# A change to a kernel

A Trainium2 kernel in raw Bass. Each change is traced through the code before it is run; then its result is given, and at the end why.

## The inputs

From the reference program:

~~~python
kernel_name = 'mk_gnn_resnorm_d1_gnn_r8_8547be'
_drawn_inputs = setup_inputs
def setup_inputs(seed: int=0):
    np.random.seed(seed)
    _w = jnp.asarray
    def _rec_inputs():
        import jax
        import jax.numpy as jnp
        _gk = jax.random.key(seed)
        x = -0.0001006 + 1 * jax.random.normal(jax.random.fold_in(_gk, 1), (12500, 96), jnp.float32)
        _s = jax.random.randint(jax.random.fold_in(_gk, 2), (200000,), 0, 12500, jnp.int32)
        _d = jax.random.randint(jax.random.fold_in(_gk, 3), (200000,), 0, 12500, jnp.int32)
        _loop = jnp.arange(12500, dtype=jnp.int32)
        src = jnp.concatenate([_s, _d, _loop])
        dst = jnp.concatenate([_d, _s, _loop])
        _o = jnp.argsort(dst, stable=True)
        src = src[_o]
        dst = dst[_o]
        edge_attr_96 = 5.93493e-05 + 1.00006 * jax.random.normal(jax.random.fold_in(_gk, 11), (412500, 96), jnp.float32)
        return (x, src, dst, edge_attr_96)
    x, src, dst, edge_attr_96 = _rec_inputs()
    def _L0_gnn_setup():
        import jax, jax.numpy as jnp
        import numpy as np
        N_NODES = 6250
        N_EDGES = 100000
        IN_DIM = 96
        NUM_HEADS = 8
        HEAD_DIM = IN_DIM // NUM_HEADS
        key = jax.random.key(seed)
        ks = jax.random.split(key, 11)
        s = 1.0 / np.sqrt(IN_DIM)
        return {'x': jax.random.normal(ks[0], (N_NODES, IN_DIM), dtype=jnp.float32), 'edge_index': jax.random.randint(ks[1], (2, N_EDGES), 0, N_NODES, dtype=jnp.int64), 'edge_attr': jax.random.normal(ks[2], (N_EDGES, IN_DIM), dtype=jnp.float32), 'Wq': jax.random.normal(ks[3], (IN_DIM, IN_DIM), dtype=jnp.float32) * s, 'bq': jax.random.normal(ks[4], (IN_DIM,), dtype=jnp.float32) * s, 'Wk': jax.random.normal(ks[5], (IN_DIM, IN_DIM), dtype=jnp.float32) * s, 'bk': jax.random.normal(ks[6], (IN_DIM,), dtype=jnp.float32) * s, 'We': jax.random.normal(ks[7], (IN_DIM, IN_DIM), dtype=jnp.float32) * s, 'be': jax.random.normal(ks[8], (IN_DIM,), dtype=jnp.float32) * s, 'Wv': jax.random.normal(ks[9], (IN_DIM, IN_DIM), dtype=jnp.float32) * s, 'bv': jax.random.normal(ks[10], (IN_DIM,), dtype=jnp.float32) * s}
    _L0_gnn_all = _L0_gnn_setup()
    _L0_gnn_in = {k: v for k, v in _L0_gnn_all.items() if k in ('Wq', 'bq', 'Wk', 'bk', 'We', 'be', 'Wv', 'bv')}
    del _L0_gnn_all
    return {'x': x, 'src': src, 'dst': dst, 'edge_attr_96': edge_attr_96, 'L0_gnn_Wq': _L0_gnn_in['Wq'], 'L0_gnn_bq': _L0_gnn_in['bq'], 'L0_gnn_Wk': _L0_gnn_in['Wk'], 'L0_gnn_bk': _L0_gnn_in['bk'], 'L0_gnn_We': _L0_gnn_in['We'], 'L0_gnn_be': _L0_gnn_in['be'], 'L0_gnn_Wv': _L0_gnn_in['Wv'], 'L0_gnn_bv': _L0_gnn_in['bv']}
def setup_inputs(seed=0):
    import zlib
    import numpy as np
    out = dict(_drawn_inputs(seed))
    spreads = {}
    factors = {}
    for name, (base, spread) in spreads.items():
        noise = np.random.default_rng([zlib.crc32(name.encode()), seed]).standard_normal(out[name].shape)
        drawn = base * np.exp(spread * noise) if base else spread * noise
        out[name] = jnp.asarray(drawn.astype(out[name].dtype))
    for name, factor in factors.items():
        out[name] = (out[name] * factor).astype(out[name].dtype)
    return out
~~~

## The kernel

This version passes the check below. Parts that the changes do not touch are left out, as marked.

~~~python
from contextlib import ExitStack
import concourse.bass as bass
from concourse import mybir
ALU = mybir.AluOpType
ACT = mybir.ActivationFunctionType
AX_X = mybir.AxisListType.X
F32 = mybir.dt.float32
BF16 = mybir.dt.bfloat16
I32 = mybir.dt.int32
I16 = mybir.dt.int16
U8 = mybir.dt.uint8
P = 128
HEADS = 8
G = 4
CHUNK = P * G
WIN = 32
WIN_SHIFT = 5
PARTS = 3
# ... lines 19 to 28 stand in the diff
RING = 16
KV_RING = 16
HALF = 4
EA_RING = 16
EA_GROUP = 4
AHEAD = 8
# ... lines 35 to 38 left out
NP = 125
NP16 = 112
BATCH = 4
NOWHERE = -20000
FAR = 255
def at_least(engine, sem, value):
    if not (isinstance(value, int) and value <= 0):
        engine.wait_ge(sem, value)
def run_steps(engine, step, chunks, lag, round_values=None, lead=0, unroll=RING, ahead=0, first=1):
    rounds = (chunks - 1 - ahead) // unroll
    for s in range(-lead, first * unroll):
        step(s, s % unroll, None)
    with engine.Fori(first, rounds) as i:
        value = None if round_values is None else round_values(i)
        for u in range(unroll):
            step(i * unroll + u, u, None if value is None else value(u))
    for s in range(rounds * unroll, chunks + lag):
        step(s, s % unroll, None)
def run_batches(engine, step, batches, lag, shift=0, unroll=4, ahead=0):
# ... lines 58 to 65 left out
def gnn_kernel(nc, x, src, dst, edge_attr, Wq, bq, Wk, bk, We, be, Wv, bv, out):
    N, D = x.shape
    E = src.shape[0]
    HD = D // HEADS
    DA = D + 1
    DZ = D + HEADS
    C = (E + CHUNK - 1) // CHUNK
    FULL = E // CHUNK
    DUP = C * CHUNK - E
    NQ = 115
    NJ = FULL // NQ
    TILES = N // NP
    N_PAD = (N + WIN + P - 1) // P * P
    QSCALE = float(HD) ** -0.5
    EPS_LN = 1e-5
    assert EA_GROUP == HALF and EA_RING == RING == KV_RING == IDX_RING and AHEAD % HALF == 0 and AHEAD + HALF < RING
    assert NQ * NJ == FULL and FULL == C - 1 and NP * TILES == N
# ... lines 83 to 89 stand in the diff
    off_dram = nc.dram_tensor("offset_by_chunk", (C * CHUNK,), U8)
    base_dram = nc.dram_tensor("chunk_base", (C,), I32)
    extra_dram = nc.dram_tensor("chunk_extra_windows", (C,), I32)
    with ExitStack() as ctx:
        def sb(name, shape, dt=F32):
            return ctx.enter_context(nc.sbuf_tensor(name, shape, dt))
        def sem(name):
            return ctx.enter_context(nc.semaphore(name))
# ... lines 98 to 101 left out
        iota = sb("iota", [P, P])
# ... lines 103 to 106 left out
        ident = sb("ident", [P, P])
        w_kvq = sb("w_kvq", [DA, 3 * D])
        w_e = sb("w_e", [DA, D])
        kv_mem = sb("kv_mem", [P, KV_RING * G * 2 * D])
# ... lines 111 to 124 stand in the diff
        q_out = msg_mem[:, 2 * BATCH * D:2 * BATCH * D + 2 * BATCH * PARTS * D].bitcast(BF16).rearrange(
            "p (u j k d) -> p u j k d", j=BATCH, k=PARTS, d=D)
# ... lines 127 to 130 left out
        dst_end_row = kv_mem[0:1, 12 * BATCH * D:12 * BATCH * D + CHUNK].bitcast(I32)
        dst16_end = kv_mem[0:1, 12 * BATCH * D + CHUNK:12 * BATCH * D + CHUNK * 3 // 2].bitcast(I16)
        dst_end = sb("dst_end", [P, G], I32)
        src_end = sb("src_end", [P, G], I32)
        lohi = sb("lohi", [P, 4, NJ])
        lohi_i = sb("lohi_i", [P, 4, NJ], I32)
        lohi_end = sb("lohi_end", [1, 4])
# ... lines 138 to 142 left out
        rel = sb("rel", [P, C * G], I16)
# ... lines 144 to 147 left out
        q_win = sb("q_win", [SEL_READ, RING, D], BF16)
        src_idx = sb("src_idx", [P, IDX_RING, G], I32)
        eaT = sb("eaT", [DA, DEPTH, CHUNK])
        away = sb("away", [SEL, 2, CHUNK], BF16)
        ohT = sb("ohT", [SEL, MSG_RING, CHUNK], BF16)
# ... lines 153 to 161 left out
        z_inv = sb("z_inv", [P, 2, BATCH, HEADS])
# ... lines 163 to 170 left out
        bank = [ctx.enter_context(nc.psum_tensor(f"bank{i}", [P, 512], F32)) for i in range(8)]
        e_ps = [bank[i][:, 0:G * D] for i in range(DEPTH)]
# ... lines 173 to 182 stand in the diff
        ident_ready = sem("ident_ready")
        ones_ready = sem("ones_ready")
# ... lines 185 to 190 left out
        src_end_in = sem("src_end_in")
# ... lines 192 to 194 left out
        ends_in = sem("ends_in")
# ... lines 196 to 215 left out
        dst16_made = sem("dst16_made")
        dst16_stored = sem("dst16_stored")
        off8_made = sem("off8_made")
# ... lines 219 to 221 left out
        node_id_ready = sem("node_id_ready")
# ... lines 223 to 226 left out
        ea_in = [sem(f"ea_in{i}") for i in range(EA_RING // EA_GROUP)]
        off_b_in = [sem(f"off_b_in{i}") for i in range(RING // HALF)]
        q_win_in = [sem(f"q_win_in{i}") for i in range(RING // HALF)]
        src_copied = sem("src_copied")
        loads_allowed = sem("loads_allowed")
# ... lines 232 to 237 stand in the diff
        kq_done = sem("kq_done")
        kqe_done = sem("kqe_done")
# ... lines 240 to 244 left out
        f_ea_in = sem("f_ea_in")
        f_src_in = sem("f_src_in")
# ... lines 247 to 252 stand in the diff
        f_ohT_built = sem("f_ohT_built")
        f_q_added = sem("f_q_added")
# ... lines 255 to 297 left out
        def landed(engine, sems, c, u, per_load, place=None):
# ... lines 299 to 301 left out
            else:
                place = u if place is None else place
# ... lines 304 to 309 left out
        def taken(engine, sem, value=1):
            engine.wait_ge(sem, value)
            engine.sem_clear(sem)
        f_looked = sem("f_looked")
        def further_pass(engine, chunk, every=None):
            reach = engine.value_load(most[0:1, 0:1], min_val=0, max_val=N // WIN)
            with engine.If(reach > 0):
                with engine.Fori(0, C) as c:
# ... lines 318 to 322 left out
                    engine.sem_inc(f_looked, 1)
        def wait_all(engine, sems):
            for u in range(4):
                engine.wait_ge(sems[u], 32 * ((BATCHES - u + 3) // 4))
        def wait_batch(engine, sems, b, u):
            ring = len(sems)
            engine.wait_ge(sems[u], 32 * (b // ring + 1) if isinstance(b, int) else (b - u) * (32 // ring) + 32)
# ... lines 330 to 332 left out
        def load_edges(engine, s, g):
            count = min(EA_GROUP, C - s) if isinstance(s, int) else EA_GROUP
# ... lines 335 to 355 stand in the diff
        block = ctx.enter_context(nc.Block())
        @block.sync
        def _(sp):
            def store_rows(b, u):
                sp.wait_ge(kv_evac_act, b + 1)
                sp.wait_ge(kv_evac_dve, b + 1)
                for lo, hi in NODE_PARTS:
                    sp.dma_start(kv_t[lo:hi, bass.ds(b * BATCH, BATCH), :], kv_out[lo:hi, u, :, :]).then_inc(kv_stored[u], 16)
# ... lines 364 to 374 left out
            def load_queries(u, base):
                sp.dma_start(q_win[:, u, :], q_dram[bass.ds(base * PARTS, SEL_READ), :]).then_inc(q_win_in[u // HALF], 16)
            def half_round(s, h, bases):
                sp.wait_ge(pe_step, s - HALF)
# ... lines 379 to 403 left out
            lead = AHEAD // HALF
            for s in range(HALF, RING, HALF):
                half_round(s, (s // HALF + lead) % groups, None)
            with sp.Fori(1, rounds) as i:
                for g in range(groups):
                    if g % 2 == 0:
                        bases = load_bases(sp, i * RING + g * HALF + AHEAD)
                    half_round(i * RING + g * HALF, (g + lead) % groups, bases[g % 2 * HALF:g % 2 * HALF + HALF])
            for s in range(rounds * RING, C - AHEAD, HALF):
                half_round(s, (s // HALF + lead) % groups, None)
            sp.wait_ge(most_ready, 1)
            def first_edge_of(c):
                return nc.s_assert_within(c * CHUNK - (c // (C - 1)) * DUP, 0, E - CHUNK,
                                          skip_runtime_bounds_check_because="c is below C")
# ... lines 418 to 426 stand in the diff
                with sp.Fori(0, extra) as j:
                    taken(sp, f_load_go)
                    row = within(base + (j + 1) * WIN)
                    sp.dma_start(q_win[0:SEL, 0, :], q_dram[bass.ds(row * PARTS, SEL), :]).then_inc(f_q_win_in, 16)
                taken(sp, f_chunk_done)
            def load_res(b, u):
                for lo, hi in NODE_PARTS:
                    sp.dma_start(x_res[lo:hi, u, :, :], x_t[lo:hi, bass.ds(b * BATCH, BATCH), :]).then_inc(x_res_in[u], 16)
# ... lines 435 to 439 left out
            def output(b, u):
# ... lines 441 to 443 left out
                if not isinstance(b, int) or b >= 2:
                    v = (u - 2) % OUT_RING
                    sp.wait_ge(y_ready, b - 1)
                    for lo, hi in NODE_PARTS:
                        sp.dma_start(out_t[lo:hi, bass.ds((b - 2) * BATCH, BATCH), :], y[lo:hi, v, :, :]).then_inc(y_stored[v], 16)
# ... lines 449 to 452 left out
        def _(pool):
            nc.gpsimd.iota(iota_i, pattern=[[1, P]], base=0, channel_multiplier=0).then_inc(iota_made, 1)
            nc.gpsimd.iota(part_i[:, :], pattern=[[0, 1]], base=0, channel_multiplier=1).then_inc(iota_made, 1)
            pool.wait_ge(iota_made, 2)
            nc.gpsimd.iota(sel_row_i[:, :], pattern=[[0, 1]], base=0,
                           channel_multiplier=(512 + PARTS - 1) // PARTS).then_inc(iota_made, 1)
            pool.wait_ge(iota_made, 3)
            for j in range(NJ):
                for lo, hi in ((0, NP16), (NP16, NQ)):
# ... lines 462 to 473 stand in the diff
            pool.wait_ge(ones_ready, 1)
            nc.gpsimd.memset(accT[:, N:N_PAD], 0.0).then_inc(acc_zeroed, 1)
            pool.wait_ge(acc_zeroed, 1)
# ... lines 477 to 486 stand in the diff
            pool.wait_ge(src_in, 32 * NJ)
# ... lines 488 to 497 stand in the diff
            pool.wait_ge(range_ready, 1)
            pool.dma_start(base_dram[0:FULL].rearrange("(q j) -> q j", j=NJ), lohi_i[0:NQ, 0, :]).then_inc(range_stored, 16)
            pool.dma_start(extra_dram[0:FULL].rearrange("(q j) -> q j", j=NJ), lohi_i[0:NQ, 3, :]).then_inc(range_stored, 16)
            pool.dma_start(base_dram[FULL:C].rearrange("(a r) -> a r", a=1), lohi_end_i[:, 0:1]).then_inc(range_stored, 16)
            pool.dma_start(extra_dram[FULL:C].rearrange("(a r) -> a r", a=1), lohi_end_i[:, 3:4]).then_inc(range_stored, 16)
            wait_all(pool, kv_stored)
            def step(s, u, _):
                slot = u % KV_RING
                room = max(KV_RING // 2, KV_RING - max(0, s - KV_RING) // 6) if isinstance(s, int) else KV_RING // 2
                at_least(pool, msg_ready, s - room + 1)
# ... lines 508 to 513 left out
                for g in range(G):
                    pool.indirect_dma_start(kv[:, slot, g, :], None, kv_dram[:, :],
                                            bass.IndirectOffsetOnAxis(ap=src_idx[:, u % IDX_RING, g:g + 1], axis=0)
                                            ).then_inc(kv_in[slot], 16)
# ... lines 518 to 542 left out
        def _(pe):
            pe.wait_ge(ident_ready, 1)
            def node_batch(b, u):
                h = u % 2
                if not isinstance(b, int) or b < BATCHES:
                    wait_batch(pe, x_in_landed, b, u)
                    at_least(pe, x_copied, b - 1)
                    for j in range(BATCH):
                        last = nc.tensor.transpose(bank[h][0:D, j * NP:(j + 1) * NP], x_in[0:NP, u, j, :],
                                                   ident[0:NP, 0:NP])
                    last.then_inc(x_turned, 1)
                if not isinstance(b, int) or b >= 1:
# ... lines 555 to 558 left out
                    at_least(pe, kv_evac_act, m - 1)
                    at_least(pe, kv_evac_dve, m - 1)
                    for j in range(BATCH):
                        out_ps = bank[2 + 2 * (1 - h) + j // 2][0:NP, j % 2 * 2 * D:(j % 2 + 1) * 2 * D]
                        last = nc.tensor.matmul(out_ps, xT[:, (m * BATCH + j) * NP:(m * BATCH + j + 1) * NP], w_kvq[:, 0:2 * D],
                                                start=True, stop=True)
                        if j % 2 == 1:
                            last.then_inc(kv_done, 1)
# ... lines 567 to 573 stand in the diff
                j = b - TURN_DST
                if 0 <= j < NJ:
                    pe.wait_ge(dst_float, 1)
                    at_least(pe, rel_made, j)
                    turn(j, dst_nat, bank[6], dst_turned)
                elif NJ <= j < 2 * NJ:
                    pe.wait_ge(src_float, 1)
                    pe.wait_ge(src_made, j - NJ + 1)
                    turn(j - NJ, src_nat, bank[7], src_turned)
            def query_batch(b, u):
                at_least(pe, q_first_off, b - 3)
                for j in range(BATCH):
                    last = nc.tensor.matmul(bank[2 + u][0:NP, j * D:(j + 1) * D], xT[:, (b * BATCH + j) * NP:(b * BATCH + j + 1) * NP],
                                            w_kvq[:, 2 * D:3 * D], start=True, stop=True)
                last.then_inc(q_done, 1)
# ... lines 589 to 593 left out
            pe.wait_ge(q_first_off, BATCHES)
            pe.wait_ge(rel_made, NJ + 1)
            pe.wait_ge(src_made, NJ + 1)
# ... lines 597 to 607 stand in the diff
                        nc.tensor.matmul(e_ps[v][:, g * D:(g + 1) * D], eaT[:, v, g * P:(g + 1) * P],
                                         w_e[:, :], start=True, stop=True)
# ... lines 610 to 625 stand in the diff
                    taken(pe, f_q_win_in, 16)
                    for g in range(G):
# ... lines 628 to 633 stand in the diff
                                            start=True, stop=True)
                last.then_inc(f_e_ready, 1)
# ... lines 636 to 638 left out
                taken(pe, f_msg_ready)
                with pe.Fori(0, extra) as j:
                    taken(pe, f_oh_built)
                    for g in range(G):
                        last = nc.tensor.matmul(sum_ps[1], msg[:, 0, g, :], oh[:, 0, g, :],
                                                start=(g == 0), stop=(g == G - 1))
                    last.then_inc(f_sums_ready, 1)
# ... lines 646 to 652 left out
            def turn_back(b, u):
                h = u % 2
                at_least(pe, y_attended, b - 1)
                for j in range(BATCH):
                    last = nc.tensor.transpose(bank[h][0:NP, j * DZ:(j + 1) * DZ], acc_cols[:, b * BATCH + j, :], ident[0:DZ, 0:DZ])
# ... lines 658 to 661 left out
        def _(act):
# ... lines 663 to 691 left out
            def query_batch(b, u):
# ... lines 693 to 698 left out
                if not isinstance(b, int) or 1 <= b <= BATCHES:
                    act.wait_ge(q_first_off, b)
                    nc.scalar.copy(q_out[0:NP, (u - 1) % 4, :, 1, :], q_rest[0:NP, (u - 1) % 2, :, :]).then_inc(q_second, 1)
                if not isinstance(b, int) or b >= 2:
                    v = (u - 2) % 4
                    act.wait_ge(q_parts_ready, b - 1)
                    for lo, hi in NODE_PARTS:
                        act.dma_start(q_t[lo:hi, bass.ds((b - 2) * BATCH, BATCH), :, :], q_out[lo:hi, v, :, :, :]).then_inc(q_stored[v], 16)
# ... lines 707 to 709 left out
            def step(s, u, _):
                m, t, w = s - 1, s + DEPTH, (u + DEPTH) % RING
                if not isinstance(s, int) or 0 <= m < C:
                    act.wait_ge(score_ready, m + 1)
# ... lines 714 to 719 stand in the diff
                    nc.scalar.activation(away[:, u % 2, :], off_b[0:SEL, w, :], ACT.Abs,
                                         bias=minus_row[0:SEL, 0:1]).then_inc(away_done, 1)
                    act.wait_ge(away_done, t + 1)
                    nc.scalar.activation(ohT[:, w % MSG_RING, :], away[:, u % 2, :], ACT.Relu, bias=1.0, scale=-1.0).then_inc(ohT_built, 1)
                    if isinstance(s, int) and s == -1:
                        nc.scalar.copy(accT[:, N // 2:N], acc_first[:, 0:1].to_broadcast((P, N - N // 2))).then_inc(acc_zeroed, 1)
                if u % IDX_GROUP == 0 and (not isinstance(s, int) or s > 0):
# ... lines 727 to 732 stand in the diff
                taken(act, f_chunk_done_act)
            def sources(c):
                nc.scalar.copy(src_idx[:, 0, :], src_tab[:, bass.ds(c * G, G)]).then_inc(f_src_in, 1)
# ... lines 736 to 740 left out
            def output(b, u):
                if not isinstance(b, int) or 1 <= b <= BATCHES:
                    h = (u - 1) % 2
                    act.wait_ge(var_ready, b)
                    nc.scalar.activation(std[0:NP, h, :], mean_var[0:NP, h, :, 1], ACT.Sqrt, bias=eps[0:NP, 0:1]).then_inc(rooted, 1)
                if not isinstance(b, int) or b >= 2:
                    v = (u - 2) % OUT_RING
                    act.wait_ge(coef_ready, b - 1)
                    for j in range(BATCH):
                        last = nc.scalar.activation(y[0:NP, v, j, :], y[0:NP, v, j, :], ACT.Identity,
                                                    scale=std_inv[0:NP, v % 2, j:j + 1], bias=shift[0:NP, v % 2, j:j + 1])
                    last.then_inc(y_ready, 1)
            run_batches(act, output, BATCHES, 2, 0, OUT_RING)
        @block.vector
        def _(dve):
# ... lines 756 to 771 left out
            rows = dst_nat.rearrange("q (j r) -> q j r", j=NJ)
# ... lines 773 to 791 left out
            def ends():
# ... lines 793 to 796 left out
                dve.wait_ge(src_end_in, 16)
                nc.vector.tensor_copy(src_tab[:, FULL * G:C * G], src_end[:, :]).then_inc(src_made, 1)
            def ranges():
                reduced = 2 * NJ + 2
                dve.wait_ge(range_step, reduced)
                nc.vector.tensor_copy(lohi_i[0:NQ, 0, :], lohi[0:NQ, 0, :]).then_inc(range_step, 1)
                nc.vector.tensor_tensor(lohi_i[0:NQ, 2, :], lohi[0:NQ, 1, :], lohi[0:NQ, 0, :], ALU.subtract).then_inc(range_step, 1)
                nc.vector.tensor_copy(lohi_end_i[:, 0:1], lohi_end[:, 0:1]).then_inc(range_step, 1)
                nc.vector.tensor_tensor(lohi_end_i[:, 2:3], lohi_end[:, 1:2], lohi_end[:, 0:1], ALU.subtract).then_inc(range_step, 1)
                dve.wait_ge(range_step, reduced + 4)
                nc.vector.tensor_scalar(lohi_i[0:NQ, 3, :], lohi_i[0:NQ, 2, :], WIN_SHIFT, None, ALU.logical_shift_right).then_inc(range_step, 1)
                dve.wait_ge(range_step, reduced + 5)
                nc.vector.tensor_scalar(lohi_end_i[:, 3:4], lohi_end_i[:, 2:3], WIN_SHIFT, None, ALU.logical_shift_right).then_inc(range_ready, 1)
            REL_PIECES = 7
# ... lines 811 to 814 left out
            def offsets(k):
                if k == 0:
                    dve.wait_ge(rel_made, NJ + 1)
                lo, hi = k * C // REL_PIECES, (k + 1) * C // REL_PIECES
                rel_cg = rel[:, lo * G:hi * G].rearrange("p (c g) -> p c g", g=G)
                nc.vector.tensor_tensor(rel_cg, rel_cg, base_all[:, lo:hi].unsqueeze(2).to_broadcast((P, hi - lo, G)),
# ... lines 821 to 830 stand in the diff
                    ends()
                if 0 <= j < NJ:
                    destinations(j)
                elif NJ <= j < 2 * NJ:
                    sources(j - NJ)
                elif j == 2 * NJ:
                    ranges()
                node_batch(b - 1)
            def query_batch(b, u):
                if not isinstance(b, int) or b < BATCHES:
                    dve.wait_ge(q_first, b + 1)
                    at_least(dve, q_parts_ready, b - 1)
                    nc.vector.tensor_tensor(q_rest[0:NP, u % 2, :, :], bank[2 + u][0:NP, 0:BATCH * D].rearrange("p (j d) -> p j d", d=D),
                                            q_out[0:NP, u, :, 0, :], ALU.subtract).then_inc(q_first_off, 1)
                if not isinstance(b, int) or b >= 1:
                    dve.wait_ge(q_second, b)
                    nc.vector.tensor_tensor(q_out[0:NP, (u - 1) % 4, :, 2, :], q_rest[0:NP, (u - 1) % 2, :, :],
                                            q_out[0:NP, (u - 1) % 4, :, 1, :], ALU.subtract).then_inc(q_parts_ready, 1)
            for b in range(BATCHES + 1):
# ... lines 850 to 852 left out
                    tables()
                elif 1 <= k <= REL_PIECES:
                    offsets(k - 1)
            repeated_away()
# ... lines 857 to 863 stand in the diff
                sums = not isinstance(s, int) or n >= 0
                if not isinstance(s, int) or s >= 0:
                    dve.wait_ge(pe_step, a + 1)
                if not isinstance(s, int) or 1 <= a <= C:
                    dve.wait_ge(score_ready, a)
                elif a > C:
# ... lines 870 to 872 left out
                if sums:
                    if base is None:
                        base = dve.value_load(base_tab[0:1, bass.ds(n, 1)], min_val=0, max_val=N - 1)
                    acc = accT[0:DZ, bass.ds(base, WIN)]
                    nc.vector.tensor_tensor(acc, sums_of(s, v), acc, ALU.add).then_inc(acc_added, 1)
# ... lines 878 to 884 stand in the diff
                if scores:
                    dve.wait_ge(kqe_done, a + 1)
                    nc.vector.tensor_reduce(raw_score[:, :], kqe[:, :, :].rearrange("p g (h d) -> p (g h) d", d=HD),
                                            AX_X, ALU.add).then_inc(heads_summed, 1)
                if messages:
                    dve.wait_ge(exp_done, m + 1)
                    nc.vector.tensor_tensor(oh[:, um % DEPTH, :, :], column_ps[um % DEPTH].unsqueeze(1).to_broadcast((P, G, WIN)),
                                            rel[:, bass.ds(m * G, G)].unsqueeze(2).to_broadcast((P, G, WIN)),
                                            ALU.is_equal)
                    weights = weight_ps[um % DEPTH].rearrange("p (g h) -> p g h", g=G)
# ... lines 895 to 905 stand in the diff
                if scores:
                    dve.wait_ge(heads_summed, a + 1)
                    nc.vector.tensor_scalar(score[:, ua % 2, :], raw_score[:, :], -5.0, 5.0, ALU.max, ALU.min).then_inc(score_ready, 1)
            def bases_of(i):
                bases = []
                def base_of(u):
                    if u % BASES == 0:
# ... lines 913 to 919 stand in the diff
                    taken(dve, f_id_set)
                    nc.vector.tensor_tensor(f_ohT, f_dst, f_node_id[:, 0:1].to_broadcast((SEL, CHUNK)),
# ... lines 922 to 929 stand in the diff
                    dve.sem_inc(f_load_go, 1)
                    nc.vector.tensor_scalar(f_node_id[:, :], f_node_id[:, :], float(WIN), None, ALU.add).then_inc(f_id_set, 1)
                    find_queries()
                dve.wait_ge(f_kv_in, (c + 1) * (16 * G))
                nc.vector.tensor_tensor(kqe[:, :, :], kv[:, 0, :, 0:D],
                                        q_ps[0][:, 0:G * D].rearrange("p (g d) -> p g d", g=G), ALU.mult).then_inc(f_kq_done, 1)
                taken(dve, f_kq_done)
                taken(dve, f_e_ready)
                nc.vector.tensor_tensor(kqe[:, :, :], kqe[:, :, :],
                                        e_ps[0].rearrange("p (g d) -> p g d", g=G), ALU.mult).then_inc(f_kqe_done, 1)
# ... lines 940 to 945 left out
                nc.vector.tensor_tensor(msg[:, 0, :, 0:D].rearrange("p g (h d) -> p g h d", d=HD),
                                        kv[:, 0, :, D:2 * D].rearrange("p g (h d) -> p g h d", d=HD),
                                        msg[:, 0, :, D:DZ].unsqueeze(3).to_broadcast((P, G, HEADS, HD)),
                                        ALU.mult).then_inc(f_msg_ready, 1)
                nc.vector.tensor_copy(f_rel[:, :], rel[:, bass.ds(c * G, G)]).then_inc(f_rel_set, 1)
# ... lines 951 to 961 left out
            def output(b, u):
# ... lines 963 to 978 left out
                if second:
                    dve.wait_ge(res_added, b)
                    for j in range(BATCH):
                        last = nc.vector.bn_stats(y_stats[0:NP, v % 2, j, :], y[0:NP, v, j, :])
# ... lines 983 to 990 left out
                if second:
                    if not third:
                        dve.wait_ge(stats_made, b)
                    for j in range(BATCH):
                        last = nc.vector.bn_aggr(mean_var[0:NP, v % 2, j, :], y_stats[0:NP, v % 2, j, :])
# ... lines 996 to 1014 left out
~~~

## The check

Each version is built for the chip and then run in the instruction-level simulator with its race detector on. The run must end, and the outputs must be finite and agree with the reference within bounds. A version can fail by a data race, a semaphore race, a deadlock, NaN or inf, wrong values, a read of memory that it has not written, or a refusal by the build. The simulator fills memory that was never written with NaN and refuses most reads of bytes that still belong to an earlier tile.

## Change 1, to the kernel above

~~~diff
--- before.py
+++ after.py
@@ -19,10 +19,12 @@
 SUM_LAG = 5
 DEPTH = 4
 TURN_LEAD = 3
+COPY_LEAD = 2
+Q_DEPTH = 2
+TURN_DEPTH = 2
 MSG_RING = 8
 OUT_RING = 8
 TURN_DST = 9
-SQ = 32
 SEL = WIN * PARTS
 SEL_READ = 106
 SEL_LOAD = 102
@@ -83,7 +85,7 @@
     BATCHES = TILES // BATCH
     assert TILES % BATCH == 0 and BATCHES % 4 == 1 and 1 << WIN_SHIFT == WIN
     assert N_PAD < 1 << 15 and SEL <= P
-    assert G * D + 2 * WIN + G * HEADS <= 512 and D % SQ == 0 and P % SQ == 0 and BATCH * max(DZ, NP) <= 512 and NQ * G <= 512 and BATCH % 2 == 0
+    assert G * D + 2 * WIN + G * HEADS <= 512  and DUP % G == 0 and BATCH * max(DZ, NP) <= 512 and NQ * G <= 512 and BATCH % 2 == 0
     kv_dram = nc.dram_tensor("kv_table", (N, 2 * D), F32)
     q_dram = nc.dram_tensor("q_table", (N_PAD * PARTS, D), BF16)
     dst16_dram = nc.dram_tensor("dst_by_chunk", (C * CHUNK,), I16)
@@ -111,14 +113,14 @@
         kv = kv_mem[:, :].rearrange("p (c g d) -> p c g d", g=G, d=2 * D)
         x_in = kv_mem[:, 0:4 * BATCH * D].rearrange("p (u j d) -> p u j d", j=BATCH, d=D)
         kv_out = kv_mem[:, 4 * BATCH * D:12 * BATCH * D].rearrange("p (u j d) -> p u j d", j=BATCH, d=2 * D)
-        ea_mem = sb("ea_mem", [P, EA_RING * CHUNK])
-        ea = ea_mem[0:D, :].rearrange("p (c e) -> p c e", e=CHUNK)
+        ea_mem = sb("ea_mem", [P, EA_RING * G * D])
+        ea = ea_mem[:, :].rearrange("p (c g d) -> p c g d", g=G, d=D)
         lists = 14 * BATCH * D
         src_nat = kv_mem[0:NQ, lists:lists + NJ * CHUNK]
         dst16 = kv_mem[0:NQ, lists + NJ * CHUNK:lists + NJ * CHUNK * 3 // 2].bitcast(I16)
         off8 = kv_mem[0:NQ, lists + NJ * CHUNK * 3 // 2:lists + NJ * CHUNK * 7 // 4].bitcast(U8)
         off8_end = kv_mem[0:1, lists + NJ * CHUNK * 7 // 4:lists + NJ * CHUNK * 7 // 4 + CHUNK // 4].bitcast(U8)
-        dst_nat = ea_mem[0:NQ, EA_RING * CHUNK - NJ * CHUNK:EA_RING * CHUNK]
+        dst_nat = ea_mem[0:NQ, EA_RING * G * D - NJ * CHUNK:EA_RING * G * D]
         msg_mem = sb("msg_mem", [P, MSG_RING * G * DZ])
         msg = msg_mem[:, :].rearrange("p (c g f) -> p c g f", g=G, f=DZ)
         q_rest = msg_mem[:, 0:2 * BATCH * D].rearrange("p (u j d) -> p u j d", j=BATCH, d=D)
@@ -173,10 +175,12 @@
         sum_ps = [bank[i][0:DZ, G * D:G * D + WIN] for i in range(DEPTH)]
         weight_ps = [bank[i][:, G * D + WIN:G * D + WIN + G * HEADS] for i in range(DEPTH)]
         column_ps = [bank[i][:, G * D + WIN + G * HEADS:G * D + 2 * WIN + G * HEADS] for i in range(DEPTH)]
-        q_ps = bank[DEPTH:2 * DEPTH]
+        late_ps = bank[DEPTH:2 * DEPTH]
+        q_ps = bank[DEPTH:DEPTH + Q_DEPTH]
+        turn_ps = bank[DEPTH + Q_DEPTH:DEPTH + Q_DEPTH + TURN_DEPTH]
         def sums_of(s, v):
             if isinstance(s, int) and s > C:
-                return q_ps[(s - SUM_LAG) % DEPTH][0:DZ, G * D:G * D + WIN]
+                return late_ps[(s - SUM_LAG) % DEPTH][0:DZ, G * D:G * D + WIN]
             return sum_ps[v]
         iota_made = sem("iota_made")
         ident_step = sem("ident_step")
@@ -232,6 +236,7 @@
         slots_taken = sem("slots_taken")
         kv_in = [sem(f"kv_in{i}") for i in range(KV_RING)]
         pe_step = sem("pe_step")
+        ea_flipped = sem("ea_flipped")
         ea_turned = sem("ea_turned")
         away_done = sem("away_done")
         ohT_built = sem("ohT_built")
@@ -247,6 +252,7 @@
         f_dst_in = sem("f_dst_in")
         f_q_win_in = sem("f_q_win_in")
         f_kv_in = sem("f_kv_in")
+        f_flipped = sem("f_flipped")
         f_turned = sem("f_turned")
         f_e_ready = sem("f_e_ready")
         f_id_set = sem("f_id_set")
@@ -335,21 +341,24 @@
             whole = count - 1 if isinstance(s, int) and s + count == C else count
             parts = [(s * CHUNK, g * EA_GROUP, whole)] + ([(E - CHUNK, g * EA_GROUP + whole, 1)] if whole < count else [])
             for edge, slot, chunks in parts:
-                for k in range(0, D, SQ):
-                    engine.dma_start(ea[k:k + SQ, slot:slot + chunks, :].rearrange("i c (b f) -> i (c b) f", f=SQ),
-                                     edge_attr[bass.ds(edge, chunks * CHUNK), k:k + SQ].rearrange(
-                                         "(b i) f -> i b f", i=SQ)).then_inc(ea_in[g], 16)
+                engine.dma_start(ea[:, slot:slot + chunks, :, :].rearrange("p c g d -> p c (g d)"),
+                                 edge_attr[bass.ds(edge, chunks * CHUNK), :].rearrange(
+                                     "(c p g) d -> p c (g d)", p=P, g=G)).then_inc(ea_in[g], 16)
         def landed_edges(engine, c, u, place=None):
             if isinstance(c, int):
                 last = c // EA_GROUP == (C - 1) // EA_GROUP
-                engine.wait_ge(ea_in[u // EA_GROUP], 16 * (D // SQ) * (c // EA_RING + (2 if last else 1)))
+                engine.wait_ge(ea_in[u // EA_GROUP], 16 * (c // EA_RING + (2 if last else 1)))
             else:
                 place = u if place is None else place
-                engine.wait_ge(ea_in[u // EA_GROUP], (c - place) * (16 * (D // SQ) // EA_RING) + 16 * (D // SQ) * (place // EA_RING + 1))
+                engine.wait_ge(ea_in[u // EA_GROUP], (c - place) * (16 // EA_RING) + 16 * (place // EA_RING + 1))
         def load_offsets(engine, s, h):
             count = min(HALF, C - s) if isinstance(s, int) else HALF
             engine.dma_start(off_b[:, h * HALF:h * HALF + count, :], off_dram[bass.ds(s * CHUNK, count * CHUNK)].rearrange(
                 "(a c r) -> a c r", a=1, c=count).to_broadcast((SEL_LOAD, count, CHUNK))).then_inc(off_b_in[h], 16)
+        def by_edge(places):
+            return places.rearrange("q (p g) -> q g p", g=G)
+        def by_group(places):
+            return places.rearrange("q (g p) -> q g p", g=G)
         def load_x(engine, b, h):
             for lo, hi in NODE_PARTS:
                 engine.dma_start(x_in[lo:hi, h, :, :], x_t[lo:hi, bass.ds(b * BATCH, BATCH), :]).then_inc(x_in_landed[h], 16)
@@ -418,9 +427,8 @@
             def further(c, extra):
                 base = sp.value_load(base_tab[0:1, bass.ds(c, 1)], min_val=0, max_val=N - 1)
                 first_edge = first_edge_of(c)
-                for k in range(0, D, SQ):
-                    sp.dma_start(ea[k:k + SQ, 0, :].rearrange("i (b f) -> i b f", f=SQ),
-                                 edge_attr[bass.ds(first_edge, CHUNK), k:k + SQ].rearrange("(b i) f -> i b f", i=SQ)).then_inc(f_ea_in, 16)
+                sp.dma_start(ea[:, 0, :, :].rearrange("p g d -> p (g d)"),
+                             edge_attr[bass.ds(first_edge, CHUNK), :].rearrange("(p g) d -> p (g d)", g=G)).then_inc(f_ea_in, 16)
                 sp.dma_start(f_dst, dst16_dram[bass.ds(c * CHUNK, CHUNK)].rearrange(
                     "(a r) -> a r", a=1).to_broadcast((SEL, CHUNK))).then_inc(f_dst_in, 16)
                 sp.dma_start(q_win[0:SEL, 0, :], q_dram[bass.ds(base * PARTS, SEL), :]).then_inc(f_q_win_in, 16)
@@ -462,12 +470,12 @@
                     pool.dma_start(dst_nat[lo:hi, j * CHUNK:(j + 1) * CHUNK].bitcast(I32), dst[lo * NJ * CHUNK:hi * NJ * CHUNK].rearrange(
                         "(q j r) -> q j r", q=hi - lo, j=NJ)[:, j, :]).then_inc(dst_in, 16)
             pool.dma_start(dst_end_row, dst[E - CHUNK:E].rearrange("(a r) -> a r", a=1)).then_inc(ends_in, 16)
-            pool.dma_start(dst_end[:, :], dst[E - CHUNK:E].rearrange("(g p) -> p g", g=G), allow_slow_non_contiguous=True).then_inc(ends_in, 16)
+            pool.dma_start(dst_end[:, :], dst[E - CHUNK:E].rearrange("(p g) -> p g", g=G)).then_inc(ends_in, 16)
             for j in range(NJ):
                 for lo, hi in ((0, NP16), (NP16, NQ)):
                     pool.dma_start(src_nat[lo:hi, j * CHUNK:(j + 1) * CHUNK].bitcast(I32), src[lo * NJ * CHUNK:hi * NJ * CHUNK].rearrange(
                         "(q j r) -> q j r", q=hi - lo, j=NJ)[:, j, :]).then_inc(src_in, 16)
-            pool.dma_start(src_end[:, :], src[E - CHUNK:E].rearrange("(g p) -> p g", g=G), allow_slow_non_contiguous=True).then_inc(src_end_in, 16)
+            pool.dma_start(src_end[:, :], src[E - CHUNK:E].rearrange("(p g) -> p g", g=G)).then_inc(src_end_in, 16)
             nc.gpsimd.memset(pad_rows, 0.0).then_inc(pad_zeroed, 1)
             pool.wait_ge(pad_zeroed, 1)
             nc.gpsimd.memset(eaT[D:DA, :, :], 1.0).then_inc(ones_ready, 1)
@@ -477,10 +485,11 @@
             pool.wait_ge(dst_in, 32 * NJ)
             nc.gpsimd.tensor_copy(dst_nat, dst_nat.bitcast(I32)).then_inc(dst_float, 1)
             pool.wait_ge(dst_float, 1)
-            nc.gpsimd.tensor_copy(dst16, dst_nat).then_inc(dst16_made, 1)
+            nc.gpsimd.tensor_copy(dst16.rearrange("q (j g p) -> q j g p", j=NJ, g=G),
+                                  dst_nat.rearrange("q (j p g) -> q j g p", j=NJ, g=G)).then_inc(dst16_made, 1)
             pool.wait_ge(dst16_made, 1)
             pool.wait_ge(ends_in, 32)
-            nc.gpsimd.tensor_copy(dst16_end, dst_end_row).then_inc(dst16_made, 1)
+            nc.gpsimd.tensor_copy(by_group(dst16_end), by_edge(dst_end_row)).then_inc(dst16_made, 1)
             pool.wait_ge(dst16_made, 2)
             pool.dma_start(dst16_dram[0:FULL * CHUNK].rearrange("(q r) -> q r", q=NQ), dst16).then_inc(dst16_stored, 16)
             pool.dma_start(dst16_dram[FULL * CHUNK:C * CHUNK].rearrange("(a r) -> a r", a=1), dst16_end).then_inc(dst16_stored, 16)
@@ -488,10 +497,10 @@
             nc.gpsimd.tensor_copy(src_nat, src_nat.bitcast(I32)).then_inc(src_float, 1)
             for j in range(NJ):
                 pool.wait_ge(range_step, j + 1)
-                nc.gpsimd.tensor_scalar(off8[:, j * CHUNK:(j + 1) * CHUNK], dst_nat[:, j * CHUNK:(j + 1) * CHUNK],
+                nc.gpsimd.tensor_scalar(by_group(off8[:, j * CHUNK:(j + 1) * CHUNK]), by_edge(dst_nat[:, j * CHUNK:(j + 1) * CHUNK]),
                                         lohi[0:NQ, 0, j:j + 1], float(FAR), ALU.subtract, ALU.min).then_inc(off8_made, 1)
             pool.wait_ge(range_step, NJ + 1)
-            nc.gpsimd.tensor_scalar(off8_end, dst_end_row, lohi_end[:, 0:1], float(FAR), ALU.subtract, ALU.min).then_inc(off8_made, 1)
+            nc.gpsimd.tensor_scalar(by_group(off8_end), by_edge(dst_end_row), lohi_end[:, 0:1], float(FAR), ALU.subtract, ALU.min).then_inc(off8_made, 1)
             pool.wait_ge(off8_made, NJ + 1)
             pool.dma_start(off_dram[0:FULL * CHUNK].rearrange("(q r) -> q r", q=NQ), off8).then_inc(off8_stored, 16)
             pool.dma_start(off_dram[FULL * CHUNK:C * CHUNK].rearrange("(a r) -> a r", a=1), off8_end).then_inc(off8_stored, 16)
@@ -567,7 +576,7 @@
             def turn(j, nat, ps, turned):
                 for g in range(G):
                     last = nc.tensor.transpose(ps[:, g * NQ:(g + 1) * NQ],
-                                               nat[:, j * CHUNK + g * P:j * CHUNK + (g + 1) * P], ident[0:NQ, 0:NQ])
+                                               by_edge(nat[:, j * CHUNK:(j + 1) * CHUNK])[:, g, :], ident[0:NQ, 0:NQ])
                 last.then_inc(turned, 1)
             for b in range(BATCHES + 1):
                 node_batch(b, b % 4)
@@ -597,11 +606,12 @@
             pe.wait_ge(w_e_in, 32)
             pe.wait_ge(ones_ready, 1)
             def step(s, u, _):
-                n, v, w = s - SUM_LAG, u % DEPTH, (u - SUM_LAG) % MSG_RING
-                projecting = not isinstance(s, int) or s < C
+                n, v, w, t = s - SUM_LAG, u % DEPTH, (u - SUM_LAG) % MSG_RING, s + TURN_LEAD
+                projecting = not isinstance(s, int) or 0 <= s < C
                 summing = not isinstance(s, int) or n >= 0
                 if projecting:
                     pe.wait_ge(ea_turned, s + 1)
+                    at_least(pe, kq_done, s - Q_DEPTH + 1)
                     for g in range(G):
                         if g == 1:
                             pe.wait_ge(ohT_built, s + 1)
@@ -610,16 +620,25 @@
                     if u % HALF == 0:
                         landed_queries(pe, s, u)
                     for g in range(G):
-                        last = nc.tensor.matmul(q_ps[v][:, g * D:(g + 1) * D], ohT[:, u % MSG_RING, g * P:(g + 1) * P], q_win[0:SEL, u, :],
+                        last = nc.tensor.matmul(q_ps[u % Q_DEPTH][:, g * D:(g + 1) * D], ohT[:, u % MSG_RING, g * P:(g + 1) * P], q_win[0:SEL, u, :],
                                                 start=(g == 0), stop=(g == G - 1), skip_group_check=True)
-                else:
+                elif s >= C:
                     pe.wait_ge(msg_ready, n + 2 if s == C else n + 1)
                 if summing:
                     for g in range(G):
                         last = nc.tensor.matmul(sums_of(s, v), msg[:, w, g, :], oh[:, w % DEPTH, g, :],
                                                 start=(g == 0), stop=(g == G - 1), skip_group_check=True)
-                last.then_inc(pe_step, 1)
-            run_steps(pe, step, C, SUM_LAG)
+                if projecting or summing:
+                    last.then_inc(pe_step, 1)
+                if not isinstance(s, int) or t < C:
+                    w = (u + TURN_LEAD) % EA_RING
+                    if w % EA_GROUP == 0:
+                        landed_edges(pe, t, w, u + TURN_LEAD)
+                    at_least(pe, ea_turned, t - TURN_DEPTH + 1)
+                    for g in range(G):
+                        last = nc.tensor.transpose(turn_ps[w % TURN_DEPTH][0:D, g * P:(g + 1) * P], ea[:, w, g, :], ident[:, :])
+                    last.then_inc(ea_flipped, 1)
+            run_steps(pe, step, C, SUM_LAG, lead=TURN_LEAD, ahead=EA_RING + EA_GROUP)
             def further(c, extra):
                 def add_queries(first):
                     taken(pe, f_ohT_built)
@@ -628,6 +647,10 @@
                         last = nc.tensor.matmul(q_ps[0][:, g * D:(g + 1) * D], away[:, 0, g * P:(g + 1) * P], q_win[0:SEL, 0, :],
                                                 start=first and g == 0, stop=(g == G - 1), skip_group_check=True)
                     last.then_inc(f_q_added, 1)
+                taken(pe, f_ea_in, 16)
+                for g in range(G):
+                    last = nc.tensor.transpose(turn_ps[0][0:D, g * P:(g + 1) * P], ea[:, 0, g, :], ident[:, :])
+                last.then_inc(f_flipped, 1)
                 taken(pe, f_turned)
                 for g in range(G):
                     last = nc.tensor.matmul(e_ps[0][:, g * D:(g + 1) * D], eaT[:, 0, g * P:(g + 1) * P], w_e[:, :],
@@ -714,6 +737,10 @@
                     nc.scalar.activation(msg[:, (u - 1) % MSG_RING, :, D:DZ],
                                          score[:, (u - 1) % 2, :].rearrange("p (g h) -> p g h", g=G), ACT.Exp)
                     nc.scalar.activation(weight_ps[(u - 1) % DEPTH], score[:, (u - 1) % 2, :], ACT.Exp).then_inc(exp_done, 1)
+                k = s + COPY_LEAD
+                if not isinstance(s, int) or 0 <= k < C:
+                    act.wait_ge(ea_flipped, k + 1)
+                    nc.scalar.copy(eaT[0:D, (u + COPY_LEAD) % DEPTH, :], turn_ps[(u + COPY_LEAD) % TURN_DEPTH][0:D, :]).then_inc(ea_turned, 1)
                 if not isinstance(s, int) or t < C:
                     if w % HALF == 0:
                         landed_half(act, t, w)
@@ -727,6 +754,8 @@
                     copy_sources(s + IDX_AHEAD, (u + IDX_AHEAD) % IDX_RING)
             run_steps(act, step, C, 1, lead=DEPTH, ahead=IDX_RING + EA_GROUP)
             def further(c, extra):
+                taken(act, f_flipped)
+                nc.scalar.copy(eaT[0:D, 0, :], turn_ps[0][0:D, :]).then_inc(f_turned, 1)
                 taken(act, f_score_ready)
                 nc.scalar.activation(msg[:, 0, :, D:DZ], score[:, 0, :].rearrange("p (g h) -> p g h", g=G),
                                      ACT.Exp).then_inc(f_exp_done, 1)
@@ -821,10 +850,8 @@
                                         ALU.subtract).then_inc(node_id_ready, 1)
             def repeated_away():
                 dve.wait_ge(node_id_ready, REL_PIECES)
-                repeated = [min(P, DUP - g * P) for g in range(G) if g * P < DUP]
-                for g, rows in enumerate(repeated):
-                    nc.vector.memset(rel[0:rows, FULL * G + g:FULL * G + g + 1], NOWHERE).then_inc(node_id_ready, 1)
-                dve.wait_ge(node_id_ready, REL_PIECES + len(repeated))
+                nc.vector.memset(rel[0:DUP // G, FULL * G:C * G], NOWHERE).then_inc(node_id_ready, 1)
+                dve.wait_ge(node_id_ready, REL_PIECES + 1)
             for b in range(1, BATCHES + 1):
                 j = b - TURN_DST
                 if j == NJ:
@@ -857,7 +884,7 @@
             for i in range(DEPTH):
                 nc.vector.tensor_copy(column_ps[i], iota[:, 0:WIN])
             def step(s, u, base):
-                a, m, n, t = s, s - 1, s - SUM_LAG, s + TURN_LEAD
+                a, m, n = s, s - 1, s - SUM_LAG
                 ua, um, v = u % KV_RING, (u - 1) % KV_RING, u % DEPTH
                 scores = not isinstance(s, int) or 0 <= a < C
                 messages = not isinstance(s, int) or 0 <= m < C
@@ -878,7 +905,7 @@
                 if scores:
                     landed(dve, kv_in, a, ua, 16 * G, u)
                     nc.vector.tensor_tensor(kqe[:, :, :], kv[:, ua, :, 0:D],
-                                            q_ps[v][:, 0:G * D].rearrange("p (g d) -> p g d", g=G), ALU.mult).then_inc(kq_done, 1)
+                                            q_ps[u % Q_DEPTH][:, 0:G * D].rearrange("p (g d) -> p g d", g=G), ALU.mult).then_inc(kq_done, 1)
                     dve.wait_ge(kq_done, a + 1)
                     nc.vector.tensor_tensor(kqe[:, :, :], kqe[:, :, :],
                                             e_ps[v].rearrange("p (g d) -> p g d", g=G), ALU.mult).then_inc(kqe_done, 1)
@@ -895,11 +922,6 @@
                     nc.vector.tensor_tensor(msg[:, um % MSG_RING, :, 0:D].rearrange("p g (h d) -> p g h d", d=HD),
                                             kv[:, um, :, D:2 * D].rearrange("p g (h d) -> p g h d", d=HD),
                                             weights.unsqueeze(3).to_broadcast((P, G, HEADS, HD)), ALU.mult).then_inc(msg_ready, 1)
-                if not isinstance(s, int) or t < C:
-                    w = (u + TURN_LEAD) % EA_RING
-                    if w % EA_GROUP == 0:
-                        landed_edges(dve, t, w, u + TURN_LEAD)
-                    nc.vector.transpose(eaT[0:D, w % DEPTH, :], ea[:, w, :]).then_inc(ea_turned, 1)
                 if isinstance(s, int) and s == -1:
                     nc.vector.memset(accT[0:D, 0:N // 2], 0.0)
                     nc.vector.memset(accT[D:P, 0:N // 2], 1e-6).then_inc(acc_zeroed, 1)
@@ -913,7 +935,7 @@
                         bases[:] = load_bases(dve, i * RING + u - SUM_LAG)
                     return bases[u % BASES]
                 return base_of
-            run_steps(dve, step, C, SUM_LAG, bases_of, lead=TURN_LEAD, ahead=DEPTH + EA_GROUP)
+            run_steps(dve, step, C, SUM_LAG, bases_of, lead=1, ahead=DEPTH + EA_GROUP)
             def further(c, extra):
                 base = dve.value_load(base_tab[0:1, bass.ds(c, 1)], min_val=0, max_val=N - 1)
                 def find_queries():
@@ -922,8 +944,6 @@
                                             ALU.is_equal).then_inc(f_ohT_built, 1)
                     taken(dve, f_q_added)
                 nc.vector.tensor_tensor(f_node_id[:, :], sel_row[0:SEL, :], base_all[0:SEL, bass.ds(c, 1)], ALU.add).then_inc(f_id_set, 1)
-                taken(dve, f_ea_in, 16 * (D // SQ))
-                nc.vector.transpose(eaT[0:D, 0, :], ea[:, 0, :]).then_inc(f_turned, 1)
                 taken(dve, f_dst_in, 16)
                 find_queries()
                 with dve.Fori(0, extra) as j:
~~~

### Trace

1. Hunks in order.
- Constants: COPY_LEAD 2, Q_DEPTH 2, TURN_DEPTH 2 arrive and SQ goes.
- Assert: SQ terms go, `DUP % G == 0` comes.
- `ea_mem` becomes 16 slots of 384 floats; `dst_nat` moves with its end.
- `q_ps` becomes banks 4 and 5, `turn_ps` banks 6 and 7, `late_ps` banks 4 to 7.
- New semaphores `ea_flipped`, `f_flipped`.
- `load_edges`, `landed_edges`: one DMA per part; `by_edge` and `by_group` added.
- SP further pass: one edge DMA.
- Pool: `dst_end`, `src_end`, `dst16`, `off8` reordered to edge = 4p+g.
- PE: strided turns, a `kq_done` wait, flips with lead 3, flips in the further pass.
- ACT: copies `turn_ps` to `eaT` and increments `ea_turned`; the same in the further pass.
- DVE: one memset in `repeated_away`, `q_ps[u % Q_DEPTH]`, both transposes removed, lead 1.

2. Numbers. E = 412500, so C = 806, FULL = 805 and DUP = 172; 172 % 4 = 0 and the assert holds. Bank use is 384+64+32 = 480 of 512 columns. `ea_mem` shrinks from 32 to 24 KiB per partition, so no space question arises.

3. Edge order. Is it the same everywhere? The load puts edge 4p+g at `ea[p, slot, g, :]`. A turn reads `by_edge(...)[:, g, :]`, so table column g holds edge 4p+g at partition p. `dst_end` and `src_end` use `(p g) -> p g`. `by_group` writes offset g*128+p, the column that `ohT[:, g*P:(g+1)*P]` reads. A flip writes `turn_ps` column g*128+p, copied straight to `eaT`. The DUP edges 0..171 fill partitions 0..42 for all four g, which is `rel[0:DUP // G, FULL * G:C * G]`. The orders agree.

4. Landing counts. In the loop `16 // EA_RING` = 1. At u = 13, t = 16i+16 and place = 16, so the wait is 16i+32, which is i+2 loads of group 0. The last group starts at 804 in slot group 1: 51 loads plus the single-chunk part give 52 increments of 16; the formula gives 16*(50+2). These meet.

5. Operands. A flip is [128, 96] float32 through `ident[:, :]` to [96, 128] in PSUM, and four fill 512 columns, one bank. ACT reads PSUM and writes SBUF from partition 0. Row 96 of `eaT` is set by Pool, and PE waits for `ones_ready`. The four transposes share a bank, but nothing accumulates there. All legal.

6. PE rounds: (806-1-20)//16 = 49, so the loop covers s = 16..783 and the tail 784..810. At s = -3..-1 neither branch runs, so `pe_step` does not move; s = 0..810 gives 811 increments, and DVE waits for at most 811.

7. Can the start lock up? PE -3 and -2 flip chunks 0 and 1. PE -1 waits for `ea_turned` 1, which ACT gives at s = -2 after `ea_flipped` 1. PE 0 needs `ea_turned` 1, then flips chunk 3 after `ea_turned` 2, from ACT -1. In a middle trip s, `ea_turned` s+1 comes from ACT step s-2, which waits for `score_ready` s-2, from DVE step s-3, which waits for `pe_step` s-2. That is an earlier PE step, so no cycle appears.

8. Reuse. `eaT` slot k%4 is rewritten at ACT step k-2 after `score_ready` k-2, hence after PE step k-3 finished; its reader was PE step k-4. `turn_ps[t % 2]` is rewritten after `ea_turned` t-1, so chunk t-2 was copied. `q_ps[s % 2]` is rewritten after `kq_done` s-1, so chunk s-2 was read. A reload of `ea` at half round s replaces chunks s-8..s-5 and waits for `pe_step` s-4; those flips were completed before the `ea_turned` waits of those PE steps. All close.

9. The waits that went with the DVE transpose. Formerly `ea_turned` s+1 came from near the end of DVE step s-3, so it ordered PE against that step up to and including its `msg_ready`. What replaces it? From s = 2 on, `kq_done` s-1 means DVE reached step s-2, so step s-3 with its `msg_ready` and sum reads is behind it. At s = 5 the first sums read message 0, made in DVE step 1, and `kq_done` 4 covers that. The steady state closes.

10. Steps 0 and 1 have no such wait: `s - Q_DEPTH + 1` is -1 and 0, and `at_least` emits nothing. What must DVE have done by then? Right after `repeated_away()` it runs `nc.vector.tensor_copy(column_ps[i], iota[:, 0:WIN])` into banks 0..3, columns 448..479, all partitions, with no increment. PE step 0 writes `e_ps[0]`, bank 0, columns 0..383, and step 1 writes bank 1. Before, DVE's first `ea_turned` followed these copies in its queue, so PE waited behind them.

11. Does another wait still order them? PE's last printed waits before its first e matmul are `q_first_off` 25, `rel_made` 8, `src_made` 8, `w_e_in`, `ones_ready`, `ea_in` and `ea_turned`. The DVE counts are all reached before the column copies. `ea_turned` 1 now comes from ACT -2, which follows `ea_flipped` and the `ohT` work, not the copies. The first printed DVE increment after them is `acc_zeroed` at s = -1, and no printed PE or ACT line waits for it ahead of step 0. So bank 0 is reached by PE and DVE with nothing printed between. The bytes differ, but the Trainium skill's PSUM page says two engines on one bank and 32-partition quadrant at once collide even at different addresses, and that the guard must go by bank. ACT's `ohT` work may delay PE past the copies in time, but that is timing and not an order.

12. `dst_nat` aliasing. It formerly began at column 4608, slot 9, leaving load groups 0 and 1 free. Now it begins at 6144-3584 = 2560, inside slot 6 (2304..2687), so group 1 overlaps it. If group 1 is loaded early, it lands on `dst_nat` while Pool, PE or DVE still read it. The calls for the first loads are left out, so this stays a possibility in the same class.

13. Tail and further pass. `late_ps` for s = 807..810 is banks 6, 7, 4, 5. Chunks 804 and 805 were already copied from 6 and 7, and `msg_ready` 805 and 806 cover the `q_ps` reads. In the further pass a flip goes into bank 6, where DVE made a late sum read, and no printed line orders the two, but it runs only if a chunk spans more than a window; 512 sorted edges at about 33 per node span near 16 nodes, so `reach` should be 0. Values are not at risk.

14. Weighing. Layout, counts and ring reuse hold. The fault that printed lines support is the lost order between the column copies and PE's first e matmuls in banks 0 and 1; the moved `dst_nat` adds a second possible race. Whether the first is met depends on bank-level checking or timing. The forecast is a data race, with real room for a pass.

Verdict before the run: it fails with a data race (chance of passing: 41 in 100).

### Result

The version failed with a data race.

~~~text
PsumBankConflict: PSUM bank conflict (core 0): PE WRITE(bank0) and the earlier DVE WRITE(bank0) both use PSUM bank 0, partitions 0-31, and nothing orders them: the earlier instruction is DVE instruction #136 and engine PE is only synchronized with DVE instructions through #134.
Prior Instruction I-6099 : DVE TensorCopy wait:S[node_id_ready]>=8 out=[dt.float32@bank0_set+448:[[512, 128], [1, 32]]] in=[dt.float32@iota_set:[[128, 128], [1, 32]]] 
Current Instruction I-3311 :  PE Matmult wait:S[ea_turned]>=1 out=[dt.float32@bank0_set:[[512, 128], [1, 96]]] in=[dt.float32@w_e_set:[[96, 97], [1, 96]], dt.float32@eaT_set:[[2048, 97], [1, 128]]] start_tensor_calc=True stop_tensor_calc=True tile_size=(128, 128) tile_position=(0, 0) 
~~~

## Trying a fix

Steps 10 and 11 found this: DVE #136 is the first `column_ps` copy, bank 0, and PE's matmul holds only `ea_turned` >= 1, now ACT's. PE needs a count of those copies. Step 13's bank 6 flip lost DVE's `f_turned` likewise; `acc_added` restores that order.

~~~diff
--- before.py
+++ after.py
@@ -238,4 +238,5 @@
         pe_step = sem("pe_step")
         ea_flipped = sem("ea_flipped")
+        columns_set = sem("columns_set")
         ea_turned = sem("ea_turned")
         away_done = sem("away_done")
@@ -606,4 +607,5 @@
             pe.wait_ge(w_e_in, 32)
             pe.wait_ge(ones_ready, 1)
+            pe.wait_ge(columns_set, DEPTH)
             def step(s, u, _):
                 n, v, w, t = s - SUM_LAG, u % DEPTH, (u - SUM_LAG) % MSG_RING, s + TURN_LEAD
@@ -648,4 +650,5 @@
                                                 start=first and g == 0, stop=(g == G - 1), skip_group_check=True)
                     last.then_inc(f_q_added, 1)
+                pe.wait_ge(acc_added, C)
                 taken(pe, f_ea_in, 16)
                 for g in range(G):
@@ -883,5 +886,5 @@
             repeated_away()
             for i in range(DEPTH):
-                nc.vector.tensor_copy(column_ps[i], iota[:, 0:WIN])
+                nc.vector.tensor_copy(column_ps[i], iota[:, 0:WIN]).then_inc(columns_set, 1)
             def step(s, u, base):
                 a, m, n = s, s - 1, s - SUM_LAG
~~~

Four copies raise `columns_set` to `DEPTH`, and PE waits for 4 ahead of every flip and matmul, so banks 0 to 3 are handed over. DVE reaches the copies without PE's main steps, so no cycle appears. `acc_added` reaches C = 806 before the further pass. The risks are an unseen semaphore limit and a later fault, such as group 1 landing on the moved `dst_nat`; the run got past setup without reporting that one. Chance of passing: 77 in 100.

The patched version passed the check.

The pass confirms the order between the column copies and PE's steps; the patched version was not run on a chip. The `columns_set` lines cure the fault. "ahead of every flip and matmul" is too wide: `node_batch` and `query_batch` run earlier. The flips of chunks 0 to 2 need no such wait, so their overlap with the copies is given up. The bank 6 flip is new, so it lost no wait itself: what changed is that `f_turned`, ahead of PE's first matmul of the further pass, no longer comes from DVE. The `acc_added` wait is not proven: its need rests on left-out lines around `further_pass`, and if `reach` is 0, as step 13 estimates, the pass did not test it.

## Why change 1 failed

The PSUM page of the Trainium skill gives the deciding rule: two engines on one bank and 32-partition quadrant at once collide even at disjoint columns. Before the change, DVE's `nc.vector.transpose(eaT...)` raised `ea_turned` behind the copies and so protected them. On a chip an overlap would raise `PSUM_COLLISION` and could drop the DVE write; whether the two overlap in time there is uncertain, because of ACT's preceding work.

The trace in hindsight. The forecast of the trace was right. Steps 9 to 11 decided it: the removed transpose carried the order, no `kq_done` wait is emitted at s = 0 and 1, and `ea_turned` now comes from ACT. Step 12 rested on left-out first loads; the patched version keeps that layout and passes in the simulator, so no race was reported there. The claim about `reach` in step 13 is an estimate. The doubt in step 11 about timing is settled for the checker only.

To carry over. When a producer moves from one engine to another, list every earlier instruction on the old engine that its semaphore also ordered and that no other wait still orders, and check PSUM reads and writes among them by bank and quadrant, not by column.
